# A change to a kernel

A Trainium2 kernel in Tile for eight cores. Each change is traced through the code before it is run; then its result is given, and at the end why.

## The inputs

From the reference program:

~~~python
kernel_name = 'mk_adaln_d1_jaxref_r8_edb1f9'
~~~

The reference program's inputs, by name, type and shape, before any split over the cores:

~~~text
L0_attn_x: bfloat16 [1, 2048, 256]
L0_attn_A_log: bfloat16 [256, 16]
L0_attn_D_param: bfloat16 [256]
L0_attn_x_proj_w: bfloat16 [160, 256]
L0_attn_dt_proj_w: bfloat16 [256, 128]
L0_attn_dt_proj_b: bfloat16 [256]
L0_ffn_gate_w: bfloat16 [704, 256]
L0_ffn_up_w: bfloat16 [704, 256]
L0_ffn_down_w: bfloat16 [256, 704]
L0_ffn_gate_s: bfloat16 [704]
L0_ffn_up_s: bfloat16 [704]
L0_ffn_down_s: bfloat16 [256]
L0_c: bfloat16 [1, 256]
L0_wmod: bfloat16 [256, 1536]
~~~

## The kernel

This version passes the check below.

~~~python
import numpy as np
import concourse.bass as bass
import concourse.tile as tile
from concourse import mybir
from concourse.libnrt import ArmIdentity
from concourse.replica_groups import get_dma_mask_from_physical
DT = mybir.dt
ALU = mybir.AluOpType
AF = mybir.ActivationFunctionType
AX = mybir.AxisListType
F32, BF = DT.float32, DT.bfloat16
NR = 88
EIGHT = ("core_a", "core_b", "hbm")
ALL = [list(range(8))]
def input_shard_spec():
    return {"L0_attn_x": (None, EIGHT, None), "L0_ffn_gate_w": (EIGHT, None), "L0_ffn_up_w": (EIGHT, None),
            "L0_ffn_down_w": (EIGHT, None), "L0_ffn_gate_s": (EIGHT,), "L0_ffn_up_s": (EIGHT,), "L0_ffn_down_s": (EIGHT,)}
def kernel(tc, ins, outs):
    nc = tc.nc
    V, S, P, T, Y = nc.vector, nc.scalar, nc.gpsimd, nc.tensor, nc.sync
    out = outs[0]
    x = ins["L0_attn_x"][0]
    mask_tab = nc.inline_tensor(np.tril(np.ones((8, 8), np.float32), -1), name="mask_tab")
    pid = nc.sync.partition_id()
    with tc.sbuf_pool(name="sb", bufs=1) as sb, tc.psum_pool(name="ps", bufs=1) as ps, \
            tc.tile_pool(name="dr", bufs=1, space=bass.MemoryType.DRAM) as dr:
        def t(shape, dt, name):
            return sb.tile(shape, dt, name=name)
        everyS = t([128, 8, 2], F32, "everyS")
        everyH = [t([128, 8, 16], F32, "everyH%d" % h) for h in range(2)]
        full = [t([128, 8, 256], BF, "full%d" % j) for j in range(2)]
        everyW = t([128, 8, 576], BF, "everyW")
        shared = [everyW[:], everyS[:], everyH[0][:], everyH[1][:], full[0][:], full[1][:]]
        eng = mybir.EngineType
        with tc.manual_schedule(engines={eng.PE, eng.DVE, eng.Activation, eng.Pool, eng.SP}):
            xt = t([128, 2, 256], BF, "xt")
            wmod = t([128, 2, 1536], BF, "wmod")
            ccol = t([128, 2], BF, "ccol")
            dtw = t([128, 2, 128], BF, "dtw")
            xpw = t([128, 256], BF, "xpw")
            bcw = t([32, 256], BF, "bcw")
            alog = t([128, 2, 16], BF, "alog")
            dtb = t([1, 256], BF, "dtb")
            dpar = t([128, 2], BF, "dpar")
            mask = t([128, 8], F32, "mask")
            sc = t([NR, 2], BF, "sc")
            dns = t([32, 1], BF, "dns")
            wn = t([NR, 2, 256], BF, "wn")
            dwn = t([32, 8, 96], BF, "dwn")
            wmg = t([128, 2, 128], BF, "wmg")
            sendW = t([128, 576], BF, "sendW")
            ident = t([128, 128], BF, "ident")
            zeros = t([128, 512], BF, "zeros")
            ones = t([1, 256], BF, "ones")
            mhalf = t([128, 2], F32, "mhalf")
            onec = t([128, 1], F32, "onec")
            epsc = t([128, 1], F32, "epsc")
            cap = t([128, 1], F32, "cap")
            Sp = t([128, 2, 9], F32, "Sp")
            dumo = t([1, 8], F32, "dumo")
            apr = [t([128, 16, 128], F32, "apr%d" % h) for h in range(2)]
            hs = [t([128, 16, 128], BF, "hs%d" % h) for h in range(2)]
            E = [t([128, 16, 130], BF, "E%d" % h) for h in range(2)]
            wa = [t([128, 16, 128], BF, "wa%d" % h) for h in range(2)]
            qq = [t([128, 16, 128], BF, "qq%d" % h) for h in range(2)]
            ae = [t([128, 16, 128], BF, "ae%d" % h) for h in range(2)]
            G = [t([128, 16, 128], BF, "G%d" % h) for h in range(2)]
            ch = [[t([128, 16, 128], BF, "ch%d%d" % (h, j)) for j in range(2)] for h in range(2)]
            ec1 = t([128, 16, 128], BF, "ec1")
            ec0 = [t([128, 8, 128], BF, "ec0%d" % q) for q in range(2)]
            ch10 = [t([128, 8, 128], BF, "ch10%d" % q) for q in range(2)]
            sendH = [t([128, 16], F32, "sendH%d" % h) for h in range(2)]
            hc = [t([128, 16], F32, "hc%d" % h) for h in range(2)]
            hw = [t([128, 16, 8], F32, "hw%d" % h) for h in range(2)]
            dH = t([128, 16, 128], BF, "dH")
            Eh = t([128, 16, 128], BF, "Eh")
            u = t([128, 16, 130], BF, "u")
            W = t([128, 2, 16, 8], F32, "W")
            py = [ps.tile([128, 256], F32, name="py%d" % j, tag="py%d" % j, bufs=1) for j in range(2)]
            def pa():
                return ps.tile([128, 512], F32, name="pa", tag="pa", bufs=3)
            def pb():
                return ps.tile([128, 512], F32, name="pb", tag="pb", bufs=2)
            def pm():
                return ps.tile([128, 512], F32, name="pm", tag="pm", bufs=1)
            def fl(ap):
                return ap.rearrange("p a b -> p (a b)")
            def diag(out_ap, col, n):
                P.affine_select(out=out_ap, in_=col.unsqueeze(2).to_broadcast([128, n, 128]), compare_op=ALU.is_equal,
                                fill=0.0, base=0, pattern=[[0, n], [-1, 128]], channel_multiplier=1)
            V.memset(wmg[:], 0.0)
            V.memset(dwn[:, :, 88:96], 0.0)
            wmv = ins["L0_wmod"].rearrange("(k p) n -> p k n", p=128)
            Y.dma_start(out=xt[:], in_=x.rearrange("(p two) d -> p two d", two=2))
            S.dma_start(out=dtw[:], in_=ins["L0_attn_dt_proj_w"].rearrange("(k p) r -> p k r", p=128))
            P.dma_start(out=alog[:], in_=ins["L0_attn_A_log"].rearrange("(k p) n -> p k n", p=128))
            Y.dma_start(out=ccol[:], in_=ins["L0_c"].rearrange("o (k p) -> p (o k)", p=128))
            Y.dma_start(out=wmod[:, :, 0:512], in_=wmv[:, :, 0:512])
            Y.dma_start(out=xpw[:], in_=ins["L0_attn_x_proj_w"][0:128, :])
            Y.dma_start(out=bcw[:], in_=ins["L0_attn_x_proj_w"][128:160, :])
            Y.dma_start(out=dtb[:], in_=ins["L0_attn_dt_proj_b"][:].unsqueeze(0))
            Y.dma_start(out=wmod[:, :, 512:768], in_=wmv[:, :, 512:768])
            for j, nm in enumerate(("gate", "up")):
                Y.dma_start(out=sc[:, j:j + 1], in_=ins["L0_ffn_%s_s" % nm].rearrange("(p o) -> p o", o=1))
            Y.dma_start(out=wmod[:, :, 768:1280], in_=wmv[:, :, 768:1280])
            Y.dma_start(out=dpar[:], in_=ins["L0_attn_D_param"].rearrange("(k p) -> p k", p=128))
            Y.dma_start(out=dns[:], in_=ins["L0_ffn_down_s"].rearrange("(p o) -> p o", o=1))
            Y.dma_start(out=mask[:], in_=mask_tab[bass.ds(pid, 1), :].to_broadcast([128, 8]))
            V.memset(ident[:], 0.0)
            V.memset(zeros[:], 0.0)
            V.memset(mhalf[:], -0.5)
            V.memset(onec[:], 1.0)
            V.memset(epsc[:], 1e-5)
            V.memset(cap[:], 30.0)
            V.memset(Sp[:], 0.0)
            V.memset(ones[:], 1.0)
            S.preload_act_table_set("natural_log_exp_and_others")
            P.affine_select(out=ident[:], in_=ident[:], compare_op=ALU.not_equal, fill=1.0, base=0,
                            pattern=[[-1, 128]], channel_multiplier=1)
            pidp = nc.gpsimd.partition_id()
            P.dma_start(out=wmg[:, :, 0:32], in_=wmv[:, :, bass.ds(pidp * 32 + 1280, 32)])
            def warm(*sizes):
                p = pm()
                for n in sizes:
                    T.matmul(p[:, 0:n], zeros[:, 0:128], zeros[:, 0:n], start=True, stop=True)
            for j in range(2):
                T.matmul(py[j][:], zeros[:, 0:128], zeros[:, 0:256], start=True, stop=False, skip_group_check=True)
            warm(512, 512, 512, 448)
            st = t([128, 2, 6], F32, "st")
            mv = t([128, 2, 2], F32, "mv")
            ve = t([128, 2], F32, "ve")
            rs = t([128, 2], F32, "rs")
            xn = t([128, 2, 256], BF, "xn")
            sg = t([128, 2], F32, "sg")
            cs = t([128, 2], BF, "cs")
            mod = t([128, 6, 2], F32, "mod")
            Ap = t([128, 2, 16], BF, "Ap")
            dA = [t([128, 16, 128], BF, "dA%d" % h) for h in range(2)]
            def modul(ms, p):
                for i, m in enumerate(ms):
                    for h in range(2):
                        for k in range(2):
                            c0 = m * 256 + h * 128
                            T.matmul(p[:, i * 2 + h:i * 2 + h + 1], wmg[:, k, :] if m == 5 else wmod[:, k, c0:c0 + 128], cs[:, k:k + 1],
                                     start=(k == 0), stop=(k == 1))
                return p
            def modev(p, lo, hi, c):
                V.tensor_copy(out=mod[:, lo:hi, :].rearrange("p a b -> p (a b)"), in_=p[:, lo * 2:hi * 2])
                V.tensor_scalar(out=mod[:, c, :], in0=mod[:, c, :], scalar1=1.0, scalar2=None, op0=ALU.add)
            for j in range(2):
                V.bn_stats(out=st[:, j, :], in_=xt[:, j, :])
            for j in range(2):
                V.bn_aggr(out=mv[:, j, :], in_=st[:, j, :])
            S.activation(out=sg[:], in_=ccol[:], func=AF.Exp, scale=-1.0)
            S.activation(out=ve[:], in_=mv[:, :, 1], func=AF.Ln, bias=epsc[:])
            S.activation(out=rs[:], in_=ve[:], func=AF.Exp, scale=-0.5)
            V.tensor_scalar(out=sg[:], in0=sg[:], scalar1=1.0, scalar2=None, op0=ALU.add)
            V.reciprocal(out=sg[:], in_=sg[:])
            V.tensor_tensor(out=cs[:], in0=sg[:], in1=ccol[:], op=ALU.mult)
            for j in range(2):
                V.tensor_scalar(out=xn[:, j, :], in0=xt[:, j, :], scalar1=mv[:, j, 0:1], scalar2=rs[:, j:j + 1],
                                op0=ALU.subtract, op1=ALU.mult)
            dtwT = t([128, 256], BF, "dtwT")
            pw = ps.tile([128, 2, 128], BF, name="pw", tag="pb", bufs=2)
            for k in range(2):
                T.transpose(pw[:, k, :], dtw[:, k, :], ident[:])
            S.copy(out=dtwT[:], in_=fl(pw[:]))
            warm(512, 320)
            S.activation(out=Ap[:], in_=alog[:], func=AF.Exp)
            diag(dA[0][:], Ap[:, 0, :], 16)
            diag(dA[1][:, 0:4, :], Ap[:, 1, 0:4], 4)
            w2 = t([128, 2, 256], BF, "w2")
            pq = pb()
            for k in range(2):
                T.matmul(pq[:, k * 256:(k + 1) * 256], xpw[:, k * 128:(k + 1) * 128], dtwT[:], start=True, stop=True)
            S.copy(out=fl(w2[:]), in_=pq[:])
            warm(96)
            modev(modul((0, 1), pa()), 0, 2, 1)
            wbc = t([128, 2, 32], BF, "wbc")
            pw2 = ps.tile([128, 2, 32], BF, name="pw2", tag="pb", bufs=2)
            for k in range(2):
                T.transpose(pw2[:, k, :], bcw[:, k * 128:(k + 1) * 128], ident[0:32, 0:32])
            S.copy(out=wbc[:], in_=pw2[:])
            dx = t([128, 2, 256], BF, "dx")
            dxt = t([128, 2, 256], BF, "dxt")
            dsum = t([128, 2, 128], BF, "dsum")
            Sb = t([128, 2, 128], BF, "Sb")
            sendS = t([128, 2], F32, "sendS")
            cbm = t([128, 16], F32, "cbm")
            cb = t([128, 1], F32, "cb")
            dcb = t([128, 128], BF, "dcb")
            dD = t([128, 2, 128], BF, "dD")
            gt = t([128, 2, 2], F32, "gt")
            gm = t([128, 2, 2], F32, "gm")
            dsf = t([32, 1], F32, "dsf")
            ddn = t([32, 32], BF, "ddn")
            z = t([128, 2, 128], BF, "z")
            dga = t([128, 2, 128], BF, "dga")
            mga = t([128, 2, 8], F32, "mga")
            dpg = t([128, 2], F32, "dpg")
            dsc = t([NR, 2, 96], BF, "dsc")
            Sm = t([128, 2, 8], F32, "Sm")
            px = ps.tile([128, 2, 256], BF, name="px", tag="pa", bufs=3)
            for j in range(2):
                for h in range(2):
                    T.transpose(px[:, h, j * 128:(j + 1) * 128], xn[:, j, h * 128:(h + 1) * 128], ident[:])
            pgt = ps.tile([128, 2, 2], F32, name="pgt", tag="pa", bufs=3)
            warm(512, 384)
            modul((2, 5), fl(pgt[:]))
            pd = [pb(), pb()]
            for h in range(2):
                T.matmul(pd[h][:, 0:256], dtb[:, h * 128:(h + 1) * 128], ones[:], start=True, stop=False, skip_group_check=True)
            hT = t([128, 2, 256], BF, "hT")
            V.tensor_scalar(out=hT[:, 0, :], in0=px[:, 0, :], scalar1=mod[:, 1, 0:1], scalar2=mod[:, 0, 0:1],
                            op0=ALU.mult, op1=ALU.add)
            V.tensor_scalar(out=hT[:, 1, :], in0=px[:, 1, :], scalar1=mod[:, 1, 1:2], scalar2=mod[:, 0, 1:2],
                            op0=ALU.mult, op1=ALU.add)
            for k in range(2):
                for h in range(2):
                    T.matmul(pd[h][:, 0:256], w2[:, k, h * 128:(h + 1) * 128], hT[:, k, :], start=False, stop=(k == 1), skip_group_check=True)
            pbt = pm()
            for j in range(2):
                for k in range(2):
                    T.matmul(pbt[:, j * 32:(j + 1) * 32], hT[:, k, j * 128:(j + 1) * 128], wbc[:, k, :],
                             start=(k == 0), stop=(k == 1))
            bct = t([128, 2, 32], BF, "bct")
            pcc = pa()
            for k in range(2):
                T.matmul(pcc[0:16, 0:256], wbc[:, k, 16:32], hT[:, k, :], start=(k == 0), stop=(k == 1))
            spt = [t([128, 256], F32, "spt%d" % h) for h in range(2)]
            dl = t([128, 2, 256], BF, "dl")
            S.activation(out=spt[0][:], in_=pd[0][:, 0:256], func=AF.Relu, scale=-1.0, bias=cap[:])
            S.activation(out=spt[0][:], in_=spt[0][:], func=AF.Exp, scale=-1.0, bias=cap[:])
            S.activation(out=spt[0][:], in_=spt[0][:], func=AF.Ln, bias=onec[:])
            V.tensor_scalar(out=spt[1][:], in0=pd[1][:, 0:256], scalar1=30.0, scalar2=None, op0=ALU.min)
            S.activation(out=spt[1][:], in_=spt[1][:], func=AF.Exp)
            S.activation(out=spt[1][:], in_=spt[1][:], func=AF.Ln, bias=onec[:])
            V.tensor_copy(out=fl(bct[:]), in_=pbt[:, 0:64])
            V.tensor_scalar(out=gt[:], in0=pgt[:], scalar1=0.0, scalar2=2.0, op0=ALU.is_ge, op1=ALU.mult)
            V.tensor_copy(out=gm[:], in_=pgt[:])
            V.tensor_scalar(out=dsc[:, 0, :], in0=ident[0:NR, 0:96], scalar1=sc[:, 0:1], scalar2=None, op0=ALU.mult)
            V.scalar_tensor_tensor(out=gm[:], in0=gm[:], scalar=-1.0, in1=gm[:], op0=ALU.mult, op1=ALU.max)
            V.tensor_scalar(out=dsc[:, 1, :], in0=ident[0:NR, 0:96], scalar1=sc[:, 1:2], scalar2=None, op0=ALU.mult)
            V.tensor_scalar(out=gm[:], in0=gm[:], scalar1=0.25, scalar2=None, op0=ALU.max)
            V.scalar_tensor_tensor(out=gt[:], in0=gt[:], scalar=-1.0, in1=gm[:], op0=ALU.add, op1=ALU.mult)
            V.tensor_tensor(out=cbm[:], in0=bct[:, 0, 0:16], in1=bct[:, 0, 16:32], op=ALU.mult)
            def softplus(h):
                V.tensor_tensor(out=dl[:, h, :], in0=spt[h][:], in1=pd[h][:, 0:256], op=ALU.max)
            cc16 = t([16, 256], BF, "cc16")
            M = [t([128, 16, 128], BF, "M%d" % j) for j in range(2)]
            for q in range(2):
                for j in (1, 0):
                    diag(M[j][:, q * 4:q * 4 + 4, :], bct[:, j, q * 4:q * 4 + 4], 4)
            with tc.collective(replica_groups=ALL, shared_outs=shared, sems=6) as cc:
                def bcast(i, dst, srcap, acq):
                    cc.remote_dma_broadcast_einops(dst, srcap, remote_sem=cc.sems[i], repeat="R p f -> S p R f")
                    cc.wait_inc(cc.sems[i], 16, acquire=[acq])
                def A1(g):
                    h, ns = g // 4, slice((g % 4) * 4, (g % 4) * 4 + 4)
                    pe = pa()
                    T.matmul(pe[:], dl[:, h, 128:256], fl(dA[h][:, ns, :]), start=True, stop=True)
                    S.activation(out=fl(wa[h][:, ns, :]), in_=pe[:], func=AF.Exp, scale=-1.0)
                def A2(g):
                    h, ns = g // 4, slice((g % 4) * 4, (g % 4) * 4 + 4)
                    pe = pa()
                    for n in range(4):
                        T.matmul(pe[:, n * 128:(n + 1) * 128], dA[h][:, (g % 4) * 4 + n, :], dsum[:, h, :], start=True, stop=True)
                    S.activation(out=apr[h][:, ns, 1:128], in_=pe[:].rearrange("p (n k) -> p n k", n=4)[:, :, 1:128], func=AF.Exp, scale=-1.0)
                def Q(g):
                    h, ns = g // 4, slice((g % 4) * 4, (g % 4) * 4 + 4)
                    V.tensor_tensor(out=qq[h][:, ns, :], in0=wa[h][:, ns, :],
                                    in1=dxt[:, 0:1, h * 128:(h + 1) * 128].to_broadcast([128, 4, 128]), op=ALU.mult)
                pps = {}
                def PPa(g):
                    h, ns = g // 4, slice((g % 4) * 4, (g % 4) * 4 + 4)
                    pp = pps[g] = pb()
                    T.matmul(pp[:], dxt[:, 1, h * 128:(h + 1) * 128], fl(M[1][:, ns, :]), start=True, stop=False, skip_group_check=True)
                def PPb(g):
                    h, pp = g // 4, pps[g]
                    for n in range(4):
                        m = (g % 4) * 4 + n
                        T.matmul(pp[:, n * 128:(n + 1) * 128], qq[h][:, m, :], M[0][:, m, :], start=False, stop=(n == 3), skip_group_check=True)
                def PP(g):
                    PPa(g)
                    PPb(g)
                def SC(g):
                    h, ns = g // 4, slice((g % 4) * 4, (g % 4) * 4 + 4)
                    V.tensor_tensor_scan(out=fl(hs[h][:, ns, :]), data0=fl(apr[h][:, ns, :]), data1=pps[g][:],
                                         initial=0.0, op0=ALU.mult, op1=ALU.add)
                def P2x(g, rhs, o):
                    pe = pa()
                    for n in range(4):
                        T.matmul(pe[:, n * 128:(n + 1) * 128], dA[g // 4][:, (g % 4) * 4 + n, :], rhs, start=True, stop=True)
                    S.activation(out=o, in_=pe[:].rearrange("p (n k) -> p n k", n=4), func=AF.Exp, scale=-1.0)
                def P2a(g):
                    h, ns = g // 4, slice((g % 4) * 4, (g % 4) * 4 + 4)
                    P2x(g, dl[:, h, 0:128], ae[h][:, ns, :])
                def P2b(g):
                    h, ns = g // 4, slice((g % 4) * 4, (g % 4) * 4 + 4)
                    P2x(g, Sb[:, h, :], E[h][:, ns, 1:129])
                def mul(e, o, a, b, n0, n1):
                    e.tensor_tensor(out=o[:, n0:n1, :], in0=a[:, n0:n1, :], in1=b[:, n0:n1, :], op=ALU.mult)
                CR = t([128, 16, 256], BF, "CR")
                Co, Ce = CR[:, :, 128:256], CR[:, :, 0:128]
                def mG(e, h, n0, n1):
                    mul(e, G[h], ae[h], Ce, n0, n1)
                def mCH(h, j):
                    if h:
                        mul(V, ch[1][1], hs[1], Co, 0, 16)
                    elif j:
                        mul(V, ch[0][1], u[:, :, 1:129], Co, 0, 16)
                    else:
                        mul(V, ch[0][0], u[:, :, 0:128], G[0], 0, 16)
                def last_ch(q):
                    a = slice(q * 8, q * 8 + 8)
                    V.tensor_tensor(out=ch10[q][:, :, 1:128], in0=hs[1][:, a, 0:127], in1=G[1][:, a, 1:128], op=ALU.mult)
                def last_ec(q):
                    a = slice(q * 8, q * 8 + 8)
                    V.tensor_tensor(out=ec0[q][:], in0=E[1][:, a, 0:128], in1=G[1][:, a, :], op=ALU.mult)
                def weigh(h):
                    V.tensor_tensor(out=hw[h][:], in0=W[:, h], in1=everyH[h][:].rearrange("p j n -> p n j"), op=ALU.mult)
                def carry(h):
                    V.tensor_reduce(out=hc[h][:], in_=hw[h][:], op=ALU.add, axis=AX.X)
                def DX(h):
                    V.tensor_tensor(out=dx[:, h, :], in0=dl[:, h, :], in1=hT[:, h, :], op=ALU.mult)
                    V.tensor_tensor(out=dsum[:, h, :], in0=dl[:, h, 0:128], in1=dl[:, h, 128:256], op=ALU.add)
                def DXT(h):
                    pdx = ps.tile([128, 2, 128], BF, name="pdx%d" % h, tag="pm", bufs=1)
                    for j in range(2):
                        T.transpose(pdx[:, j, :], dx[:, h, j * 128:(j + 1) * 128], ident[:])
                    V.tensor_copy(out=dxt[:, :, h * 128:(h + 1) * 128], in_=pdx[:])
                def SB(h):
                    V.tensor_tensor_scan(out=Sb[:, h, :], data0=dsum[:, h, :], data1=zeros[:, 0:128], initial=0.0, op0=ALU.add, op1=ALU.add)
                cdr = dr.tile([16, 256], BF, name="cdr")
                softplus(0)
                A1(0)
                DX(0)
                softplus(1)
                DXT(0)
                A2(0)
                PPa(0)
                A1(1)
                A2(1)
                Q(0)
                PPb(0)
                V.tensor_copy(out=cc16[:], in_=pcc[0:16, 0:256])
                Y.dma_start(out=cdr[:], in_=cc16[:])
                Y.dma_start(out=CR[:], in_=cdr[:].unsqueeze(0).to_broadcast([128, 16, 256]))
                for j, nm in enumerate(("gate", "up")):
                    Y.dma_start(out=wn[:, j, :], in_=ins["L0_ffn_%s_w" % nm][:, :])
                Y.dma_start(out=dwn[:, :, 0:88], in_=ins["L0_ffn_down_w"].rearrange("p (r c) -> p r c", r=8))
                V.tensor_reduce(out=cb[:], in_=cbm[:], op=ALU.add, axis=AX.X)
                for h in range(2):
                    P.memset(apr[h][:, :, 0:1], 0.0)
                    P.memset(E[h][:, :, 0:1], 1.0)
                    P.memset(ch10[h][:, :, 0:1], 0.0)
                SC(0)
                DX(1)
                PPa(1)
                Q(1)
                PPb(1)
                DXT(1)
                A1(2)
                A2(2)
                SB(0)
                SB(1)
                V.tensor_copy(out=sendS[:], in_=Sb[:, :, 127])
                bcast(0, everyS[:], sendS[:], everyS[:])
                diag(M[1][:, 8:16, :], bct[:, 1, 8:16], 8)
                diag(M[0][:, 8:16, :], bct[:, 0, 8:16], 8)
                diag(dA[1][:, 4:8, :], Ap[:, 1, 4:8], 4)
                diag(dA[1][:, 8:16, :], Ap[:, 1, 8:16], 8)
                SC(1)
                Q(2)
                PP(2)
                A1(3)
                A2(3)
                diag(dga[:], gt[:, 0, :], 2)
                P.tensor_tensor(out=Sm[:], in0=everyS[:].rearrange("p j h -> p h j"), in1=mask[:].unsqueeze(1).to_broadcast([128, 2, 8]), op=ALU.mult)
                P.tensor_tensor(out=dpg[:], in0=gt[:, 0, :], in1=dpar[:], op=ALU.mult)
                P.tensor_tensor(out=dsf[:], in0=gt[0:32, 1, 0:1], in1=dns[:], op=ALU.mult)
                P.tensor_tensor(out=mga[:], in0=mask[:].unsqueeze(1).to_broadcast([128, 2, 8]), in1=gt[:, 0, :].unsqueeze(2).to_broadcast([128, 2, 8]), op=ALU.mult)
                diag(dD[:], dpg[:], 2)
                diag(dcb[:].unsqueeze(1), cb[:], 1)
                P2a(0)
                A1(4)
                A2(4)
                Q(3)
                PP(3)
                SC(2)
                P2a(1)
                mG(P, 0, 0, 4)
                for h in range(2):
                    V.tensor_tensor_scan(out=Sp[:, h, 7::-1], data0=Sm[:, h, ::-1], data1=zeros[:, 0:8], initial=0.0, op0=ALU.add, op1=ALU.add)
                A1(5)
                A2(5)
                V.tensor_scalar(out=ddn[:], in0=ident[0:32, 0:32], scalar1=dsf[:], scalar2=None, op0=ALU.mult)
                Q(4)
                PP(4)
                SC(3)
                P.tensor_copy(out=sendH[0][:], in_=hs[0][:, :, 127])
                for h in range(2):
                    P.tensor_tensor(out=W[:, h], in0=Ap[:, h, :].unsqueeze(2).to_broadcast([128, 16, 8]),
                                    in1=Sp[:, h, 1:9].unsqueeze(1).to_broadcast([128, 16, 8]), op=ALU.mult)
                bcast(1, everyH[0][:], sendH[0][:], everyH[0][:])
                mG(P, 0, 4, 8)
                P2a(2)
                A1(6)
                A2(6)
                S.activation(out=W[:], in_=W[:], func=AF.Exp, scale=-1.0)
                for h in range(2):
                    P.tensor_tensor(out=W[:, h], in0=W[:, h], in1=(mga[:, 1:2, :] if h else mask[:].unsqueeze(1)).to_broadcast([128, 16, 8]), op=ALU.mult)
                mG(P, 0, 8, 12)
                Q(5)
                PP(5)
                SC(4)
                P2a(3)
                mG(P, 0, 12, 16)
                A1(7)
                A2(7)
                Q(6)
                PP(6)
                SC(5)
                P2b(0)
                P2b(1)
                Q(7)
                PP(7)
                weigh(0)
                SC(6)
                carry(0)
                P2b(2)
                P2b(3)
                def eh(a, b):
                    P.tensor_tensor(out=Eh[:, a:b, :], in0=E[0][:, a:b, 1:129], in1=hc[0][:, a:b].unsqueeze(2).to_broadcast([128, b - a, 128]), op=ALU.mult)
                eh(4, 8)
                SC(7)
                P.tensor_copy(out=sendH[1][:], in_=hs[1][:, :, 127])
                bcast(2, everyH[1][:], sendH[1][:], everyH[1][:])
                eh(8, 12)
                eh(12, 16)
                P.tensor_copy(out=u[:, :, 0:1], in_=hc[0][:].unsqueeze(2))
                for g in range(4, 8):
                    P2b(g)
                pw3 = pb()
                for j in range(2):
                    for k in range(2):
                        c0 = (j * 2 + k) * 96
                        T.matmul(pw3[:, c0:c0 + 96], wn[:, j, k * 128:(k + 1) * 128], dsc[:, j, :], start=True, stop=True)
                svw = sendW[:].rearrange("p (c q) -> p c q", c=16)
                S.copy(out=svw[:, :, 0:24].rearrange("p c (jk a) -> p jk c a", a=6), in_=pw3[:, 0:384].rearrange("p (jk c a) -> p jk c a", jk=4, c=16))
                pw4 = pb()
                for a in range(6):
                    T.matmul(pw4[:, a * 32:a * 32 + 32], fl(dwn[:])[:, a::6], ddn[:], start=True, stop=True)
                S.copy(out=svw[:, :, 24:36].rearrange("p c (a e) -> p a c e", a=6), in_=pw4[:, 0:192].rearrange("p (a c e) -> p a c e", a=6, c=16))
                P2a(4)
                P2a(5)
                for j in range(2):
                    for h in range(2):
                        T.matmul(py[j][:, h * 128:(h + 1) * 128], hT[:, h, j * 128:(j + 1) * 128], dD[:, h, :], start=False, stop=False, skip_group_check=True)
                for j in range(2):
                    T.matmul(py[j][:], ident[:], xt[:, j, :], start=False, stop=False, skip_group_check=True)
                def ysum(h, j, a, rhs, last=False, n0=0, cnt=16):
                    for n in range(cnt):
                        T.matmul(py[j][:, h * 128:(h + 1) * 128], a[:, n, :], rhs[:, h, :] if rhs is dga else rhs[:, n0 + n, :], start=False,
                                 stop=(last and n == cnt - 1), skip_group_check=True)
                bcast(5, everyW[:], sendW[:], everyW[:])
                mCH(1, 1)
                ysum(1, 1, ch[1][1], dga)
                for n in range(4):
                    V.tensor_scalar(out=Eh[:, n, :], in0=E[0][:, n, 1:129], scalar1=hc[0][:, n:n + 1], scalar2=None, op0=ALU.mult)
                weigh(1)
                carry(1)
                V.tensor_tensor(out=u[:, :, 1:129], in0=hs[0][:], in1=Eh[:], op=ALU.add)
                diag(dH[:, 4:8, :], hc[1][:, 4:8], 4)
                diag(dH[:, 8:16, :], hc[1][:, 8:16], 8)
                for n in range(4):
                    S.activation(out=dH[:, n, :], in_=ident[:], func=AF.Copy, scale=hc[1][:, n:n + 1])
                P2a(6)
                P2a(7)
                pmo = ps.tile([128, 2, 2], F32, name="pmo", tag="pb", bufs=2)
                modul((3, 4), fl(pmo[:]))
                S.copy(out=mod[:, 3, :], in_=pmo[:, 0, :])
                S.activation(out=mod[:, 4, :], in_=pmo[:, 1, :], func=AF.Identity, bias=onec[:])
                pz = pm()
                for h in range(2):
                    T.matmul(pz[:, h * 128:(h + 1) * 128], dxt[:, 0, h * 128:(h + 1) * 128], dcb[:], start=True, stop=True)
                S.copy(out=fl(z[:]), in_=pz[:, 0:256])
                S.activation(out=dumo[:, 3:4], in_=z[0:1, 0, 0:1], func=AF.Silu)
                for h in range(2):
                    T.matmul(py[0][:, h * 128:(h + 1) * 128], z[:, h, :], dga[:, h, :], start=False, stop=False, skip_group_check=True)
                warm(512, 512)
                for a in (0, 4, 8):
                    mG(P, 1, a, a + 4)
                mCH(0, 1)
                ysum(0, 1, ch[0][1], dga)
                mul(V, ec1, E[1][:, :, 1:129], Co, 0, 16)
                ysum(1, 1, ec1, dH, True)
                mCH(0, 0)
                ysum(0, 0, ch[0][0], dga)
                x1 = t([128, 2, 256], F32, "x1")
                st2 = t([128, 2, 6], F32, "st2")
                mv2 = t([128, 2, 2], F32, "mv2")
                rs2 = t([128, 2], F32, "rs2")
                xn2 = [t([128, 256], BF, "xn2%d" % j) for j in range(2)]
                h2 = [[t([128, 128], BF, "h2%d%d" % (j, h)) for h in range(2)] for j in range(2)]
                sil = t([128, 2, 6, 128], BF, "sil")
                hd = t([128, 2, 6, 128], BF, "hd")
                res = t([128, 2, 256], BF, "res")
                ov = out[0].rearrange("(r p two) d -> p r two d", r=8, two=2)
                def x1stat(j):
                    V.bn_stats(out=st2[:, j, :], in_=py[j][:])
                    V.bn_aggr(out=mv2[:, j, :], in_=st2[:, j, :])
                    V.tensor_scalar(out=rs2[:, j:j + 1], in0=mv2[:, j, 1:2], scalar1=1e-5, scalar2=None, op0=ALU.add)
                    P.tensor_tensor(out=rs2[:, j:j + 1], in0=rs2[:, j:j + 1], in1=mhalf[:, 0:1], op=ALU.pow)
                def xnorm(j):
                    V.tensor_scalar(out=xn2[j][:], in0=py[j][:], scalar1=mv2[:, j, 0:1], scalar2=rs2[:, j:j + 1],
                                    op0=ALU.subtract, op1=ALU.mult)
                sq = t([128, 4], F32, "sq")
                scr = t([128, 256], BF, "scr")
                def act_norm():
                    nmu, ssq, nmr = sq[:, 1:2], sq[:, 2:3], sq[:, 3:4]
                    S.activation(out=x1[:, 1, :], in_=py[1][:], func=AF.Copy, accum_out=sq[:, 0:1])
                    P.tensor_scalar(out=nmu, in0=sq[:, 0:1], scalar1=-1.0 / 256, scalar2=None, op0=ALU.mult)
                    S.activation(out=scr[:], in_=x1[:, 1, :], func=AF.Square, bias=nmu, accum_out=ssq)
                    P.tensor_scalar(out=ssq, in0=ssq, scalar1=1.0 / 256, scalar2=1e-5, op0=ALU.mult, op1=ALU.add)
                    P.tensor_tensor(out=rs2[:, 1:2], in0=ssq, in1=mhalf[:, 0:1], op=ALU.pow)
                    P.tensor_tensor(out=nmr, in0=nmu, in1=rs2[:, 1:2], op=ALU.mult)
                    S.activation(out=xn2[1][:], in_=x1[:, 1, :], func=AF.Identity, scale=rs2[:, 1:2], bias=nmr)
                def hrows(j):
                    pt = [ps.tile([128, 128], BF, name="pt%d" % h, tag=tg, bufs=b) for h, (tg, b) in enumerate((("pb", 2), ("pm", 1)))]
                    for h in range(2):
                        T.transpose(pt[h][:], xn2[j][:, h * 128:(h + 1) * 128], ident[:])
                    return pt
                def hmod(j, pt):
                    S.activation(out=h2[j][0][:], in_=pt[0][:], func=AF.Identity, scale=mod[:, 4, 0:1], bias=mod[:, 3, 0:1])
                    if j:
                        S.activation(out=h2[j][1][:], in_=pt[1][:], func=AF.Identity, scale=mod[:, 4, 1:2], bias=mod[:, 3, 1:2])
                    else:
                        V.tensor_scalar(out=h2[j][1][:], in0=pt[1][:], scalar1=mod[:, 4, 1:2], scalar2=mod[:, 3, 1:2],
                                        op0=ALU.mult, op1=ALU.add)
                def x1copy(j):
                    S.copy(out=x1[:, j, :], in_=py[j][:])
                pgs = {}
                def GUmm(j, a, b, pg):
                    w = (b - a) * 128
                    pgs[j, a] = pg
                    for it in range(a, b):
                        for g_ in range(2):
                            c0 = g_ * w + (it - a) * 128
                            for k in range(2):
                                T.matmul(pg[:, c0:c0 + 128], fl(everyW[:])[:, (g_ * 2 + k) * 6 + it::36], h2[j][k][:], start=(k == 0), stop=(k == 1))
                def GUact(j, a, b):
                    S.activation(out=fl(sil[:, j, a:b, :]), in_=pgs[j, a][:, 0:(b - a) * 128], func=AF.Silu)
                def GU(j, a, b, pg=None):
                    GUmm(j, a, b, pg or pa())
                    GUact(j, a, b)
                def HD(j, a, b):
                    w = (b - a) * 128
                    V.tensor_tensor(out=fl(hd[:, j, a:b, :]), in0=fl(sil[:, j, a:b, :]), in1=pgs[j, a][:, w:2 * w], op=ALU.mult)
                pos = {}
                def DN(j, a, b):
                    if a == 0:
                        pos[j] = pb()
                    for it in range(a, b):
                        T.matmul(pos[j][:, 0:256].rearrange("p (rc e) -> p rc e", e=2), hd[:, j, it, :],
                                 everyW[:].rearrange("p r (c q) -> p (r c) q", q=36)[:, :, 24 + it * 2:26 + it * 2], start=(it == 0), stop=(it == 5))
                def RES(j):
                    V.tensor_tensor(out=res[:, j, :], in0=pos[j][:, 0:256], in1=x1[:, j, :], op=ALU.add)
                def FIN(j):
                    sem = cc.sems[4 - j]
                    for arm in tc.SwitchCoreId([eng.Pool, eng.SP], n=512):
                        chip = [ArmIdentity(arm // 8 * 8 + k, n=512) for k in range(8)]
                        to = next(c for c in chip if c.logical % 8 == 0).pa
                        masks = [get_dma_mask_from_physical(c.pa.phys, to.phys) for c in chip]
                        r = arm.logical % 8
                        cc.remote_dma(full[j][:, r, :], res[:, j, :], remote_sem=sem, pid=to.pnc, routing_id=to.rid,
                                      dma_engine_mask=masks[arm % 8])
                        if r == 0:
                            cc.wait_inc(sem, sum(bin(m).count("1") for m in masks), acquire=[full[j][:]])
                            Y.dma_start(out=ov[:, :, j, :], in_=full[j][:])
                V.tensor_tensor(out=G[1][:, 12:16, :], in0=ae[1][:, 12:16, :], in1=Ce[:, 12:16, :], op=ALU.mult)
                act_norm()
                last_ch(0)
                ysum(1, 0, ch10[0], dga, cnt=8)
                last_ch(1)
                ysum(1, 0, ch10[1], dga, cnt=8)
                last_ec(0)
                ysum(1, 0, ec0[0], dH, cnt=8)
                last_ec(1)
                ysum(1, 0, ec0[1], dH, True, n0=8, cnt=8)
                pt1 = hrows(1)
                hmod(1, pt1)
                x1stat(0)
                GU(1, 0, 2)
                GU(1, 2, 4)
                xnorm(0)
                HD(1, 0, 2)
                pt0 = ps.tile([128, 128], BF, name="pt0", tag="pb", bufs=2), ps.tile([128, 128], BF, name="pt1", tag="pm", bufs=1)
                g3 = pa()
                GUmm(1, 4, 6, g3)
                for h in range(2):
                    T.transpose(pt0[h][:], xn2[0][:, h * 128:(h + 1) * 128], ident[:])
                hmod(0, pt0)
                GUact(1, 4, 6)
                x1copy(0)
                HD(1, 2, 4)
                HD(1, 4, 6)
                GU(0, 0, 2)
                GU(0, 2, 4)
                DN(1, 0, 6)
                HD(0, 0, 2)
                GU(0, 4, 5)
                GU(0, 5, 6, py[1])
                HD(0, 2, 4)
                RES(1)
                FIN(1)
                DN(0, 0, 4)
                HD(0, 4, 5)
                DN(0, 4, 5)
                HD(0, 5, 6)
                DN(0, 5, 6)
                RES(0)
                FIN(0)
~~~

## The check

Each version is built for the chip and then run in the instruction-level simulator with its race detector on. The run must end, and the outputs must be finite and agree with the reference within bounds. A version can fail by a data race, a semaphore race, a deadlock, NaN or inf, wrong values, a read of memory that it has not written, or a refusal by the build. The simulator fills memory that was never written with NaN and refuses most reads of bytes that still belong to an earlier tile. Tile gives a tile its slot at its first write; tiles of one tag take their slots in the order in which the code first writes them, while other ready work may be reordered; a deadlock over slots is found when the kernel is built. The race detector takes semaphore waits and drains, with what follows from them, as order. Queue order serves between TensorE's matmuls and transposes, except in the row-tile case below; on another engine it does not order a compute instruction's write after an earlier compute instruction's read, whatever the distance. It also counts as data races, when nothing orders them, two engines on one PSUM bank and 32-partition quadrant, reads included; two matmuls from different row tiles of one tiling mode into one bank and quadrant; and two Pool instructions in which different Q7 cores both read or both write the same 16 partitions, the cores being counted from each operand's start partition. A wait on an engine's compute instruction covers its earlier compute instructions. Most reads of SBUF or PSUM bytes last written under another tensor's name are refused, padding included.

## Change 1, to the kernel above

~~~diff
--- before.py
+++ after.py
@@ -55,7 +55,6 @@
             mhalf = t([128, 2], F32, "mhalf")
             onec = t([128, 1], F32, "onec")
             epsc = t([128, 1], F32, "epsc")
-            cap = t([128, 1], F32, "cap")
             Sp = t([128, 2, 9], F32, "Sp")
             dumo = t([1, 8], F32, "dumo")
             apr = [t([128, 16, 128], F32, "apr%d" % h) for h in range(2)]
@@ -111,7 +110,6 @@
             V.memset(mhalf[:], -0.5)
             V.memset(onec[:], 1.0)
             V.memset(epsc[:], 1e-5)
-            V.memset(cap[:], 30.0)
             V.memset(Sp[:], 0.0)
             V.memset(ones[:], 1.0)
             S.preload_act_table_set("natural_log_exp_and_others")
@@ -170,12 +168,11 @@
             diag(dA[0][:], Ap[:, 0, :], 16)
             diag(dA[1][:, 0:4, :], Ap[:, 1, 0:4], 4)
             w2 = t([128, 2, 256], BF, "w2")
+            modev(modul((0, 1), pa()), 0, 2, 1)
             pq = pb()
             for k in range(2):
                 T.matmul(pq[:, k * 256:(k + 1) * 256], xpw[:, k * 128:(k + 1) * 128], dtwT[:], start=True, stop=True)
             S.copy(out=fl(w2[:]), in_=pq[:])
-            warm(96)
-            modev(modul((0, 1), pa()), 0, 2, 1)
             wbc = t([128, 2, 32], BF, "wbc")
             pw2 = ps.tile([128, 2, 32], BF, name="pw2", tag="pb", bufs=2)
             for k in range(2):
@@ -204,12 +201,12 @@
             for j in range(2):
                 for h in range(2):
                     T.transpose(px[:, h, j * 128:(j + 1) * 128], xn[:, j, h * 128:(h + 1) * 128], ident[:])
+            pd = [pb(), pb()]
+            for h in range(2):
+                T.matmul(pd[h][:, 0:256], dtb[:, h * 128:(h + 1) * 128], ones[:], start=True, stop=False, skip_group_check=True)
             pgt = ps.tile([128, 2, 2], F32, name="pgt", tag="pa", bufs=3)
             warm(512, 384)
             modul((2, 5), fl(pgt[:]))
-            pd = [pb(), pb()]
-            for h in range(2):
-                T.matmul(pd[h][:, 0:256], dtb[:, h * 128:(h + 1) * 128], ones[:], start=True, stop=False, skip_group_check=True)
             hT = t([128, 2, 256], BF, "hT")
             V.tensor_scalar(out=hT[:, 0, :], in0=px[:, 0, :], scalar1=mod[:, 1, 0:1], scalar2=mod[:, 0, 0:1],
                             op0=ALU.mult, op1=ALU.add)
@@ -227,26 +224,19 @@
             pcc = pa()
             for k in range(2):
                 T.matmul(pcc[0:16, 0:256], wbc[:, k, 16:32], hT[:, k, :], start=(k == 0), stop=(k == 1))
+            cc16 = t([16, 256], BF, "cc16")
             spt = [t([128, 256], F32, "spt%d" % h) for h in range(2)]
             dl = t([128, 2, 256], BF, "dl")
-            S.activation(out=spt[0][:], in_=pd[0][:, 0:256], func=AF.Relu, scale=-1.0, bias=cap[:])
-            S.activation(out=spt[0][:], in_=spt[0][:], func=AF.Exp, scale=-1.0, bias=cap[:])
-            S.activation(out=spt[0][:], in_=spt[0][:], func=AF.Ln, bias=onec[:])
-            V.tensor_scalar(out=spt[1][:], in0=pd[1][:, 0:256], scalar1=30.0, scalar2=None, op0=ALU.min)
-            S.activation(out=spt[1][:], in_=spt[1][:], func=AF.Exp)
-            S.activation(out=spt[1][:], in_=spt[1][:], func=AF.Ln, bias=onec[:])
+            for h in range(2):
+                V.tensor_scalar(out=spt[h][:], in0=pd[h][:, 0:256], scalar1=30.0, scalar2=None, op0=ALU.min)
+                S.activation(out=spt[h][:], in_=spt[h][:], func=AF.Exp)
+                S.activation(out=spt[h][:], in_=spt[h][:], func=AF.Ln, bias=1.0)
             V.tensor_copy(out=fl(bct[:]), in_=pbt[:, 0:64])
+            V.tensor_copy(out=cc16[:], in_=pcc[0:16, 0:256])
             V.tensor_scalar(out=gt[:], in0=pgt[:], scalar1=0.0, scalar2=2.0, op0=ALU.is_ge, op1=ALU.mult)
             V.tensor_copy(out=gm[:], in_=pgt[:])
-            V.tensor_scalar(out=dsc[:, 0, :], in0=ident[0:NR, 0:96], scalar1=sc[:, 0:1], scalar2=None, op0=ALU.mult)
-            V.scalar_tensor_tensor(out=gm[:], in0=gm[:], scalar=-1.0, in1=gm[:], op0=ALU.mult, op1=ALU.max)
-            V.tensor_scalar(out=dsc[:, 1, :], in0=ident[0:NR, 0:96], scalar1=sc[:, 1:2], scalar2=None, op0=ALU.mult)
-            V.tensor_scalar(out=gm[:], in0=gm[:], scalar1=0.25, scalar2=None, op0=ALU.max)
-            V.scalar_tensor_tensor(out=gt[:], in0=gt[:], scalar=-1.0, in1=gm[:], op0=ALU.add, op1=ALU.mult)
-            V.tensor_tensor(out=cbm[:], in0=bct[:, 0, 0:16], in1=bct[:, 0, 16:32], op=ALU.mult)
             def softplus(h):
                 V.tensor_tensor(out=dl[:, h, :], in0=spt[h][:], in1=pd[h][:, 0:256], op=ALU.max)
-            cc16 = t([16, 256], BF, "cc16")
             M = [t([128, 16, 128], BF, "M%d" % j) for j in range(2)]
             for q in range(2):
                 for j in (1, 0):
@@ -332,8 +322,14 @@
                 def SB(h):
                     V.tensor_tensor_scan(out=Sb[:, h, :], data0=dsum[:, h, :], data1=zeros[:, 0:128], initial=0.0, op0=ALU.add, op1=ALU.add)
                 cdr = dr.tile([16, 256], BF, name="cdr")
+                Y.dma_start(out=cdr[:], in_=cc16[:])
+                Y.dma_start(out=CR[:], in_=cdr[:].unsqueeze(0).to_broadcast([128, 16, 256]))
+                for j, nm in enumerate(("gate", "up")):
+                    Y.dma_start(out=wn[:, j, :], in_=ins["L0_ffn_%s_w" % nm][:, :])
+                Y.dma_start(out=dwn[:, :, 0:88], in_=ins["L0_ffn_down_w"].rearrange("p (r c) -> p r c", r=8))
                 softplus(0)
                 A1(0)
+                V.tensor_tensor(out=cbm[:], in0=bct[:, 0, 0:16], in1=bct[:, 0, 16:32], op=ALU.mult)
                 DX(0)
                 softplus(1)
                 DXT(0)
@@ -341,39 +337,38 @@
                 PPa(0)
                 A1(1)
                 A2(1)
-                Q(0)
-                PPb(0)
-                V.tensor_copy(out=cc16[:], in_=pcc[0:16, 0:256])
-                Y.dma_start(out=cdr[:], in_=cc16[:])
-                Y.dma_start(out=CR[:], in_=cdr[:].unsqueeze(0).to_broadcast([128, 16, 256]))
-                for j, nm in enumerate(("gate", "up")):
-                    Y.dma_start(out=wn[:, j, :], in_=ins["L0_ffn_%s_w" % nm][:, :])
-                Y.dma_start(out=dwn[:, :, 0:88], in_=ins["L0_ffn_down_w"].rearrange("p (r c) -> p r c", r=8))
+                V.scalar_tensor_tensor(out=gm[:], in0=gm[:], scalar=-1.0, in1=gm[:], op0=ALU.mult, op1=ALU.max)
                 V.tensor_reduce(out=cb[:], in_=cbm[:], op=ALU.add, axis=AX.X)
                 for h in range(2):
                     P.memset(apr[h][:, :, 0:1], 0.0)
                     P.memset(E[h][:, :, 0:1], 1.0)
                     P.memset(ch10[h][:, :, 0:1], 0.0)
+                Q(0)
+                PPb(0)
+                A1(2)
+                PPa(1)
+                V.tensor_scalar(out=gm[:], in0=gm[:], scalar1=0.25, scalar2=None, op0=ALU.max)
+                V.tensor_scalar(out=dsc[:, 0, :], in0=ident[0:NR, 0:96], scalar1=sc[:, 0:1], scalar2=None, op0=ALU.mult)
+                V.scalar_tensor_tensor(out=gt[:], in0=gt[:], scalar=-1.0, in1=gm[:], op0=ALU.add, op1=ALU.mult)
+                V.tensor_scalar(out=dsc[:, 1, :], in0=ident[0:NR, 0:96], scalar1=sc[:, 1:2], scalar2=None, op0=ALU.mult)
                 SC(0)
-                DX(1)
-                PPa(1)
                 Q(1)
                 PPb(1)
-                DXT(1)
-                A1(2)
+                DX(1)
                 A2(2)
                 SB(0)
+                DXT(1)
                 SB(1)
+                A1(3)
+                Q(2)
                 V.tensor_copy(out=sendS[:], in_=Sb[:, :, 127])
-                bcast(0, everyS[:], sendS[:], everyS[:])
                 diag(M[1][:, 8:16, :], bct[:, 1, 8:16], 8)
                 diag(M[0][:, 8:16, :], bct[:, 0, 8:16], 8)
+                SC(1)
+                PP(2)
+                bcast(0, everyS[:], sendS[:], everyS[:])
                 diag(dA[1][:, 4:8, :], Ap[:, 1, 4:8], 4)
                 diag(dA[1][:, 8:16, :], Ap[:, 1, 8:16], 8)
-                SC(1)
-                Q(2)
-                PP(2)
-                A1(3)
                 A2(3)
                 diag(dga[:], gt[:, 0, :], 2)
                 P.tensor_tensor(out=Sm[:], in0=everyS[:].rearrange("p j h -> p h j"), in1=mask[:].unsqueeze(1).to_broadcast([128, 2, 8]), op=ALU.mult)
~~~

### Trace

**Step 1. The hunks.**
- Hunk 1 drops tile `cap`. Hunk 2 drops its memset.
- Hunk 3 moves `modev(modul((0, 1), pa()), 0, 2, 1)` ahead of `pq` and drops `warm(96)` (tags pa, pb, pm).
- Hunk 4 moves the two `pd` tiles and their bias matmuls ahead of `pgt`, `warm(512, 384)` and `modul((2, 5), ...)`.
- Hunk 5 replaces the three Relu/Exp/Ln activations of `spt[0]` with the min/Exp/Ln form for both halves and writes the Ln bias as `1.0`. `cc16` is made and copied early; the `gm` and `gt` instructions that do not read `pgt`, and the `dsc` and `cbm` instructions, leave this place.
- Hunk 6 puts the `cdr`, `CR`, `wn` and `dwn` DMAs first in the collective, and `cbm` after `A1(0)`.
- Hunk 7 reorders A1/A2/Q/PPa/PPb/DX/DXT/SB for groups 0 to 3, puts the `gm`, `gt`, `dsc` chain there, and moves `bcast(0, ...)` behind `PP(2)`.

**Step 2. Does any reader of `cap` remain?** Its only readers were the two removed activations with `bias=cap[:]`. `onec` and `epsc` keep their memsets; `onec` is still read for `mod[:, 4, :]`.

**Step 3. Is `bias=1.0` with Ln legal?** The Trainium skill's ScalarE page gives scale and bias as immediates or [128,1] pointer operands, so the engine takes it. How the builder lowers a float bias is not printed. A small doubt about a refusal stays, with no printed line that makes it one.

**Step 4. Values of softplus.** Formerly Relu(30 - x), then Exp(30 - r), gave exp(min(x, 30)). Now `op0=ALU.min` with 30.0 and then Exp gives the same. At x = 40, spt is about 30 and `softplus` takes `max` with `pd`, giving 40. At x = -2, ln(1 + 0.135) = 0.127 exceeds -2. exp(30) is about 1e13, finite in F32. The values agree.

**Step 5. Tag pb.** First writes run pw (slot 0), pq (1), pw2 (0), pd0 (1), pd1 (0). pd0 needs pq's reader, `S.copy(out=fl(w2[:]), ...)`; pd1 needs pw2's, `S.copy(out=wbc[:], ...)`. Both copies are written earlier and wait only on earlier matmuls. The order matches the one before.
- `PPa(0)` takes pd0's bank after `softplus(0)`; `PPa(1)` takes pd1's after `softplus(1)`. Both softplus calls precede `PPa(0)`.
- pps[0] and pps[1] are now open together before `SC(0)`: two tiles, two slots. pps[2] first appears in `PP(2)`, after both `SC(0)` and `SC(1)`; it needs only SC(0). pps[3] needs `SC(1)`, which is in place.
No third live tile arises.

**Step 6. Tag pa, three slots.** modul(0,1) slot 0, px 1, pgt 2, pcc 0, A1(0) 1, A2(0) 0, A1(1) 2, A2(1) 1, A1(2) 0, A2(2) 2, A1(3) 1, A2(3) 0.
- pcc waits for `modev`, now even earlier.
- A1(0) waits for the two `hT` instructions reading px.
- A2(0) waits for the `cc16` copy, pcc's reader, which now stands in the preamble ahead of the `gt` and `gm` reads.
- A1(1) waits for the `gt` and `gm` reads of pgt, both kept in the preamble. Formerly the `cc16` copy stood behind `Q(0)`; the earlier place only frees pcc's slot sooner.
- From A2(1) on, each slot is freed by an Exp on ScalarE that needs only its own matmuls.

**Step 7. Tag pm, one slot.** warm, warm, warm, pbt, pdx0, pdx1. Dropping `warm(96)` removes a tile nobody read. pdx0 needs the `bct` copy; pdx1 needs the `dxt` copy of `DXT(0)`. Both precede.

**Step 8. The open pd group.** Its bias matmul has `start=True`, and the `w2` matmuls come later with `start=False`. Do the transposes or `modul((2, 5))` clear its bits? By the skill's PSUM page, `first_mm` clears only its own bank and quadrants. pgt and warm are in other banks, and px is written before pd. The bias matmuls still come before the accumulation in TensorE's queue, so the sum survives.

**Step 9. Data for groups 0 to 2.**
- `SC(0)` reads `apr[0][:, 0:4, :]`: columns 1:128 from A2(0), column 0 from `P.memset(apr[h][:, :, 0:1], 0.0)`, still written ahead of `SC(0)`.
- `PPa(1)` reads `dxt[:, 1, 0:128]` from DXT(0) and `M[1][:, 4:8]` from the preamble diags. `Q(1)` reads `wa[0][:, 4:8]` from A1(1).
- `A1(2)` and `A2(2)` have h = 0, so they need dl, dsum and dA of half 0 only, present since DX(0).
- `Q(2)` reads `wa[0][:, 8:12]` from A1(2).
- `PP(2)` reads `M[1][:, 8:12]` and `M[0][:, 8:12]`; both diag calls are traced before it.
- `SB(1)` reads dsum half 1, written by `DX(1)` above it. `sendS` follows both SBs.
Every read has its writer under the same name above it.

**Step 10. Half 1 and group 3.** `Q(3)` reads `wa[0][:, 12:16]` from A1(3), now earlier. `A1(4)` reads `dA[1][:, 0:4]`, from the preamble; A1(5) reads 4:8, whose diag still stands before `A2(3)`. `dl` half 1 comes from softplus(1).

**Step 11. The gt chain.** The order is abs, max 0.25, then `(gt - 1) * gm`. Are there readers in between? `dga`, `dpg`, `dsf` and `mga` all come after `A2(3)`, so all see the final gt. `dsc` is read at `pw3`, far below. `cbm` precedes the `cb` reduce.

**Step 12. DMAs.** `cc16` is written by VectorE before `cdr` reads it; `CR` reads the tracked DRAM tile `cdr`. Its first reader is mG(P, 0, 0, 4), later. `dwn[:, :, 0:88]` and the memset of 88:96 are disjoint. Neither `wn` nor `dwn` has an earlier reader to overtake.

**Step 13. Could the queues lock?** VectorE: Q(0) needs A1(0); Q(1) needs A1(1); SC(1) needs PPb(1), which needs Q(1); all are earlier in their queues. TensorE: PPb(0) waits for Q(0), whose inputs were issued already; DXT(1) waits for DX(1), behind Q(1) on VectorE. Pool: the M diags need only `bct`. `bcast(0)` now follows them and needs `sendS`; `Sm`, its first reader, still follows. `bcast(1)` to `bcast(5)` keep their order and semaphores, so every core posts the same sequence. `cc.sems[0]` still has one wait of 16. No cycle is visible.

**Step 14. Bank sharing between engines.** The new min on `pd[0]` by VectorE reads a bank nobody else touches until softplus(0), also VectorE; ScalarE now reads no pd bank. The early pcc read is in its own bank, and A2(0) reuses it only on release.

**Step 15. Weighing.** No fault was found. The riskiest new access is `PPa(1)` opened before `SC(0)`, closed by `softplus(1)` having freed pd1's slot and by `bufs=2`. The float bias leaves a slight build doubt. The forecast is that the version should pass.

Verdict before the run: it passes the check (chance of passing: 90 in 100).

### Result

The version passed the check.

## Why change 1 passed

A near version read memory that it had not written, or went out of bounds:

~~~text
concourse.bass_interp.WorkerFailure: Worker process crashed during simulation: 1 (exit code 1), 2 (exit code 1), 3 (exit code 1), 4 (exit code 1), 5 (exit code 1), 6 (exit code 1), 7 (exit code 1), 8 (exit code 1)
Worker 1 raised RuntimeError: Attempt to read data for sbuf tensor apr0_136 (id: 36) accessed memory that's partially uninitialized
(The other workers' errors are in this exception's `raised`, and on stderr.)
~~~

From that version to this one:

~~~diff
--- before.py
+++ after.py
@@ -340,4 +340,8 @@
                 V.scalar_tensor_tensor(out=gm[:], in0=gm[:], scalar=-1.0, in1=gm[:], op0=ALU.mult, op1=ALU.max)
                 V.tensor_reduce(out=cb[:], in_=cbm[:], op=ALU.add, axis=AX.X)
+                for h in range(2):
+                    P.memset(apr[h][:, :, 0:1], 0.0)
+                    P.memset(E[h][:, :, 0:1], 1.0)
+                    P.memset(ch10[h][:, :, 0:1], 0.0)
                 Q(0)
                 PPb(0)
@@ -349,8 +353,4 @@
                 V.tensor_scalar(out=dsc[:, 1, :], in0=ident[0:NR, 0:96], scalar1=sc[:, 1:2], scalar2=None, op0=ALU.mult)
                 SC(0)
-                for h in range(2):
-                    P.memset(apr[h][:, :, 0:1], 0.0)
-                    P.memset(E[h][:, :, 0:1], 1.0)
-                    P.memset(ch10[h][:, :, 0:1], 0.0)
                 Q(1)
                 PPb(1)
@@ -363,8 +363,8 @@
                 Q(2)
                 V.tensor_copy(out=sendS[:], in_=Sb[:, :, 127])
+                diag(M[1][:, 8:16, :], bct[:, 1, 8:16], 8)
+                diag(M[0][:, 8:16, :], bct[:, 0, 8:16], 8)
                 SC(1)
                 PP(2)
-                diag(M[1][:, 8:16, :], bct[:, 1, 8:16], 8)
-                diag(M[0][:, 8:16, :], bct[:, 0, 8:16], 8)
                 bcast(0, everyS[:], sendS[:], everyS[:])
                 diag(dA[1][:, 4:8, :], Ap[:, 1, 4:8], 4)
~~~

The place most easily broken is the first scan. `SC(0)` reads `apr[0][:, 0:4, :]` in full, but `A2(0)` writes only columns 1:128 of it. Column 0 comes solely from `P.memset(apr[h][:, :, 0:1], 0.0)`. In this version that memset is written above `Q(0)`, hence above `SC(0)`, so the scan has a writer to depend on.

The near version put the three memsets after `SC(0)`. Its message names `apr0_136` as "partially uninitialized", which fits a tile whose columns 1:128 were written and column 0 was not. The message names no instruction, but only the `SC` scans read `apr[0]`, and `SC(0)` is the only one that stood above the memset there, so it is the reader.

The deciding rule comes from the message together with the stated check: most reads, a scan's among them, need their bytes written first. Tile derives a read-after-write edge only from a write that the code places earlier; a later memset becomes a write after that read.

The near version had the same pattern once more. `PP(2)` reads elements 8:12 of `M[1]` and `M[0]`, while the diags before the collective fill only 0:8. The two `diag(M[...][:, 8:16, :], ...)` calls stood below `PP(2)` there and stand above it here. That fault was not reported separately (alone: not run).

On a chip. No chip run of this version is shown, and a pass in the simulator leaves that open.

The trace in hindsight. The forecast was right. Step 9 decided it: it ties column 0 to the memset "still written ahead of `SC(0)`" and finds both M diags traced before `PP(2)`, the two places where the near version differs. Recounted, the slots of pa and pb, the three `warm` tiles before `pbt` and the softplus values hold. One wording in step 13 is loose: there is no `bcast(3)` or `bcast(4)`. After `bcast(0)` only 1, 2 and 5 are called, and `cc.sems[3]` and `cc.sems[4]` belong to `FIN`. Its conclusion that their order is kept holds. Step 15 ranked `PPa(1)` as the riskiest access rather than these two, though step 9 had closed them. Step 3 left the lowering of `bias=1.0` open as a guess about the builder; the pass settles that the build accepts it and that the values agree in the simulator.

To carry over. When scans or matmuls are moved forward past fills, check that every slice they read, including a separately memset edge column and the later part of a tile filled in pieces, has its writer above the read in the code.
